# A change to a kernel

A Trainium2 kernel in Tile for eight cores. Each change is traced through the code before it is run; then its result is given, and at the end why.

## The inputs

From the reference program:

~~~python
kernel_name = 'mk_macaron_d1_jaxref_r8_e4ce5d'
~~~

The reference program's inputs, by name, type and shape, before any split over the cores:

~~~text
L0_attn_x: bfloat16 [2, 512, 256]
L0_attn_ln1_g: bfloat16 [256]
L0_attn_ln1_b: bfloat16 [256]
L0_attn_ln2_g: bfloat16 [256]
L0_attn_ln2_b: bfloat16 [256]
L0_attn_tm_decay: bfloat16 [256]
L0_attn_tm_first: bfloat16 [256]
L0_attn_tm_mk: bfloat16 [1, 1, 256]
L0_attn_tm_mv: bfloat16 [1, 1, 256]
L0_attn_tm_mr: bfloat16 [1, 1, 256]
L0_attn_Wk: bfloat16 [256, 256]
L0_attn_Wv: bfloat16 [256, 256]
L0_attn_Wr: bfloat16 [256, 256]
L0_attn_Wo: bfloat16 [256, 256]
L0_attn_cm_mk: bfloat16 [1, 1, 256]
L0_attn_cm_mr: bfloat16 [1, 1, 256]
L0_attn_Wkey: bfloat16 [1024, 256]
L0_attn_Wval: bfloat16 [256, 1024]
L0_attn_Wcr: bfloat16 [256, 256]
L0_ffn_router_w: bfloat16 [8, 256]
L0_ffn_shared_gate: bfloat16 [176, 256]
L0_ffn_shared_up: bfloat16 [176, 256]
L0_ffn_shared_down: bfloat16 [256, 176]
L0_ffn_w_gate: bfloat16 [8, 176, 256]
L0_ffn_w_up: bfloat16 [8, 176, 256]
L0_ffn_w_down: bfloat16 [8, 256, 176]
~~~

## The kernel

This version passes the check below.

~~~python
import concourse.bass as bass
from concourse import mybir
from concourse.libnrt import PhysicalAddress, get_dma_mask_from_physical, logical_to_physical_core_id
BF = mybir.dt.bfloat16
F32 = mybir.dt.float32
ALU = mybir.AluOpType
ACT = mybir.ActivationFunctionType
EPS = 1e-5
NT = 130
T1 = 129
G = 65
LN_SET = "natural_log_exp_and_others"
EXP_SET = "exp_and_others"
def input_shard_spec():
    one = (("core_a", "core_b", "hbm"), None, None)
    return {"L0_ffn_w_down": one, "L0_ffn_w_up": one}
def kernel(tc, ins, outs):
    nc = tc.nc
    out = outs[0]
    with (
        tc.sbuf_pool(name="sb", bufs=1) as sb,
        tc.tile_pool(name="pT", bufs=3, space=bass.MemoryType.PSUM) as ppT,
        tc.tile_pool(name="pG", bufs=2, space=bass.MemoryType.PSUM) as ppG,
        tc.tile_pool(name="pU", bufs=2, space=bass.MemoryType.PSUM) as ppU,
        tc.tile_pool(name="pA", bufs=1, space=bass.MemoryType.PSUM) as ppA,
    ):
        _emit(tc, nc, ins, out, sb, ppT, ppG, ppU, ppA)
def _emit(tc, nc, ins, out, sb, ppT, ppG, ppU, ppA):
    every = sb.tile([128, 8, 256], BF, name="every")
    with tc.manual_schedule():
        _compute(tc, nc, ins, every, sb, ppT, ppG, ppU, ppA)
    nc.sync.dma_start(out=out.rearrange("b t h -> (b t) h").rearrange("(r p) h -> p r h", p=128), in_=every[:])
def _compute(tc, nc, ins, every, sb, ppT, ppG, ppU, ppA):
    V, S, P, PE, SP = nc.vector, nc.scalar, nc.gpsimd, nc.tensor, nc.sync
    x_rows = ins["L0_attn_x"].rearrange("b t h -> (b t) h")
    def T(shape, name, dt=F32):
        return sb.tile(shape, dt, name=name)
    idf = T([128, 128], "idf")
    idb = T([128, 128], "idb", BF)
    wg_n = T([128, 11, 256], "wg_n", BF)
    wu_n = T([88, 2, 256], "wu_n", BF)
    wuT = T([128, 8, 16, 11, 2], "wuT", BF)
    wd_n = T([128, 2, 176], "wd_n", BF)
    wdT = T([128, 11, 256], "wdT", BF)
    sg_n = T([88, 2, 256], "sg_n", BF)
    su_n = T([88, 2, 256], "su_n", BF)
    sd_n = T([128, 2, 176], "sd_n", BF)
    xn = T([G, 2, 256], "xn", BF)
    hm = T([128, 3], "hm")
    rw_n = T([8, 256], "rw_n", BF)
    wg_dr = ins["L0_ffn_w_gate"].rearrange("e i h -> (e i) h").rearrange("(p n) h -> p n h", n=11)
    pid = SP.partition_id()
    S.preload_act_table_set(LN_SET)
    P.memset(idf[:], 1.0)
    P.affine_select(out=idf[:], in_=idf[:], pattern=[[-1, 128]], compare_op=ALU.is_equal, fill=0.0, base=0, channel_multiplier=1)
    V.memset(every[:], 0.0)
    gather = tc.collective(replica_groups=[list(range(8))], shared_outs=[wuT[:], wdT[:], every[:]], sems=3)
    cc = gather.__enter__()
    P.dma_start(out=rw_n[:], in_=ins["L0_ffn_router_w"][:])
    P.dma_start(out=wg_n[:, 3:7], in_=wg_dr[:, 3:7])
    P.dma_start(out=sg_n[:], in_=ins["L0_ffn_shared_gate"].rearrange("(p n) h -> p n h", n=2))
    P.dma_start(out=su_n[:], in_=ins["L0_ffn_shared_up"].rearrange("(p n) h -> p n h", n=2))
    S.dma_start(out=wu_n[:], in_=ins["L0_ffn_w_up"].rearrange("o (k p) h -> p (o k) h", k=2))
    S.dma_start(out=wd_n[:], in_=ins["L0_ffn_w_down"].rearrange("e (p c) i -> p (e c) i", c=2))
    S.dma_start(out=wg_n[:, 0:3], in_=wg_dr[:, 0:3])
    SP.dma_start(out=xn[2:G, 0, :], in_=x_rows[bass.ds(pid * 128, 63), :])
    SP.dma_start(out=xn[0:2, 0, :], in_=x_rows[bass.ds((pid * 128 + 1022) % 1024, 2), :])
    SP.dma_start(out=xn[:, 1, :], in_=x_rows[bass.ds(pid * 128 + 63, 65), :])
    SP.dma_start(out=wg_n[:, 7:11], in_=wg_dr[:, 7:11])
    SP.dma_start(out=sd_n[:], in_=ins["L0_ffn_shared_down"].rearrange("(p c) i -> p c i", c=2))
    PN = ["ln1_g", "ln1_b", "ln2_g", "ln2_b", "tm_mk", "tm_mv", "tm_mr", "cm_mk", "cm_mr"]
    NP = len(PN)
    pr = T([NP, 256], "pr", BF)
    for i, k in enumerate(PN):
        a = ins["L0_attn_" + k]
        SP.dma_start(out=pr[i : i + 1, :], in_=a.rearrange("a b h -> (a b) h") if len(a.shape) == 3 else a[:].unsqueeze(0))
    tfr = T([1, 256], "tfr", BF)
    SP.dma_start(out=tfr[:], in_=ins["L0_attn_tm_first"][:].unsqueeze(0))
    sq_n, sqT = {}, {}
    for k in ("Wk", "Wr", "Wv", "Wo", "Wcr"):
        sq_n[k] = T([128, 2, 256], "n_" + k, BF)
        sqT[k] = T([128, 2, 128, 2], k + "T", BF)
    key_n = T([128, 8, 256], "key_n", BF)
    val_n = T([128, 2, 1024], "val_n", BF)
    for k in ("Wk", "Wr", "Wv", "Wo"):
        SP.dma_start(out=sq_n[k][:], in_=ins["L0_attn_" + k].rearrange("(p c) h -> p c h", c=2))
    SP.dma_start(out=key_n[:], in_=ins["L0_attn_Wkey"].rearrange("(p n) h -> p n h", n=8))
    SP.dma_start(out=sq_n["Wcr"][:], in_=ins["L0_attn_Wcr"].rearrange("(p c) h -> p c h", c=2))
    SP.dma_start(out=val_n[:], in_=ins["L0_attn_Wval"].rearrange("(p c) i -> p c i", c=2))
    wz = T([128, 256], "wz", BF)
    V.memset(wz[:], 0.0)
    epsc = T([128, 2], "epsc")
    V.memset(epsc[:, 0:1], EPS)
    V.memset(epsc[:, 1:2], EPS * EPS)
    ones = T([128, 128], "ones", BF)
    V.memset(ones[:], 1.0 / 256)
    one_r = T([1, T1], "one_r", BF)
    V.memset(one_r[:], 1.0)
    V.tensor_copy(out=idb[:], in_=idf[:])
    hmt = T([128, 8, 3], "hmt")
    V.memset(hmt[:], 1.0)
    V.memset(hmt[:, 0::4, 0], 0.0)
    V.memset(hmt[0:2, 0::4, 1], 0.0)
    vpid = V.partition_id()
    V.tensor_copy(out=hm[:].unsqueeze(1), in_=hmt[:, bass.ds(vpid, 1), :])
    def keep_warm(k, pool=ppT, tag="T"):
        w = pool.tile([128, 256], F32, name="warm", tag=tag)
        for i in range(k):
            PE.matmul(w[:], lhsT=wz[:, 0:128], rhs=wz[:], start=True, stop=True)
    def evac(eng, dst, src, scale=None):
        if eng is V:
            if scale is None:
                V.tensor_copy(out=dst, in_=src)
            else:
                V.tensor_scalar(out=dst, in0=src, scalar1=scale, scalar2=None, op0=ALU.mult)
        else:
            S.activation(out=dst, in_=src, func=ACT.Copy, scale=1.0 if scale is None else scale)
    wgT = T([128, 11, 128, 2], "wgT", BF)
    wuo = T([128, 176, 2], "wuo", BF)
    sT = T([128, 4, 88, 2], "sT", BF)
    sdT = T([88, 2, 2, 128], "sdT", BF)
    wdo = T([128, 2, 2, 88], "wdo", BF)
    wds = T([88, 2, 256], "wds", BF)
    keyT = T([128, 8, 128, 2], "keyT", BF)
    valT = T([128, 4, 2, 128, 2], "valT", BF)
    def words(ap):
        return ap.bitcast(F32)
    def t_w(nats, dst, eng, rows=128, pool=ppT, tag="T"):
        ps = pool.tile([128, 4, 128], F32, name="psW", tag=tag)
        for i, nat in enumerate(nats):
            PE.transpose(out=ps[:, i, 0:rows], in_=nat, identity=idf[0:rows, 0:rows])
        return lambda: evac(eng, dst, ps[:, 0 : len(nats), 0:rows])
    def flat(a):
        return words(a.rearrange("p n q c -> p n (q c)"))
    def t_gu(nat, dst, n0, n1, eng):
        return t_w([words(nat[:, n, :]) for n in range(n0, n1)], flat(dst[:, n0:n1]), eng)
    def t_sh(eng):
        return t_w([words(nat[:, n, :]) for nat in (sg_n, su_n) for n in range(2)], flat(sT[:]), eng, 88)
    def t_down():
        for c in range(2):
            V.tensor_copy(out=wdo[:, c].rearrange("p k (j n) -> p k j n", n=11), in_=wd_n[:, c].rearrange("p (j k n) -> p k j n", k=2, n=11))
        ps = ppG.tile([88, 2, 256], BF, name="psD", tag="G")
        for k in range(2):
            for c in range(2):
                PE.transpose(out=ps[:, k, c * 128 : (c + 1) * 128], in_=wdo[:, c, k, :], identity=idb[:])
        S.activation(out=wds[:], in_=ps[:], func=ACT.Copy, scale=0.25)
    def t_up():
        ps = ppA.tile([128, 2, 88], F32, name="psU", tag="a0")
        for k in range(2):
            PE.transpose(out=ps[:, k, :], in_=words(wu_n[:, k, :]), identity=idf[0:88, 0:88])
        S.activation(out=words(wuo[:].rearrange("p i c -> p (i c)")), in_=ps[:].rearrange("p k i -> p (k i)"), func=ACT.Copy)
    def send_up():
        inc = cc.remote_dma_broadcast_einops(wuT[:].rearrange("p e j n c -> p e (j n c)"), wuo[:].rearrange("p i c -> p (i c)"), remote_sem=cc.sems[1], repeat="R p f -> S p R f")
        cc.wait_inc(cc.sems[1], inc, acquire=[wuT[:]])
    def send_down():
        inc = 0
        for k in range(2):
            inc += cc.remote_dma_broadcast_einops(wdT[k::2], wds[:, k, :], remote_sem=cc.sems[0], repeat="R (j n) f -> S (R j) n f", sizes={"n": 11})
        cc.wait_inc(cc.sems[0], inc, acquire=[wdT[:]])
    def t_sd(eng):
        ps = ppT.tile([128, 8, 128], BF, name="psT", tag="T")
        for n in range(2):
            for c in range(2):
                PE.transpose(out=ps[0:88, n * 2 + c, :], in_=sd_n[:, c, n::2], identity=idb[:])
        return lambda: evac(eng, sdT[:].rearrange("p n c q -> p (n c) q"), ps[0:88, 0:4, :], scale=0.25)
    def down_w(n):
        return wdT[:, n, :] if n < 11 else sdT[:, n - 11].rearrange("p c q -> p (c q)")
    def t_sq(k, eng):
        return t_w([words(sq_n[k][:, n, :]) for n in range(2)], flat(sqT[k][:]), eng)
    def t_key(h, eng):
        return t_w([words(key_n[:, n, :]) for n in range(h * 4, h * 4 + 4)], flat(keyT[:, h * 4 : h * 4 + 4]), eng)
    def t_val(h, eng):
        nats = [words(val_n[:, c, :])[:, m::4] for m in (2 * h, 2 * h + 1) for c in range(2)]
        return t_w(nats, flat(valT[:, 2 * h : 2 * h + 2].rearrange("p m c q e -> p (m c) q e")), eng)
    hid1 = T([128, 13, NT], "hid1", BF)
    hid2 = T([128, 13, 128], "hid2", BF)
    tnh = T([128, 13, NT], "tnh", BF)
    class Hidden:
        def __init__(self, n0, n1, z, t, hid):
            self.n0, self.n1, self.z, self.t, self.hid = n0, n1, z, t, hid
            self.p = 88 if n0 >= 11 else 128
        def w(self, up, n):
            if n >= 11:
                return sT[:, 2 * up + n - 11]
            if up:
                return wuT[:, :, :, n, :].rearrange("p e j c -> p (e j) c")
            return wgT[:, n]
        def mm(self, up):
            pool, tag = (ppU, "U") if up else (ppG, "G")
            ps = pool.tile([128, 512 // self.t, self.t], F32, name="up" if up else "gp", tag=tag)
            for n in range(self.n0, self.n1):
                for c in range(2):
                    PE.matmul(ps[0 : self.p, n - self.n0, :], lhsT=self.w(up, n)[:, :, c], rhs=self.z(c), start=(n == self.n0 and c == 0), stop=(n == self.n1 - 1 and c == 1), skip_group_check=True)
            return ps[0 : self.p, 0 : self.n1 - self.n0, :]
        def gate(self):
            self.g = self.mm(0)
        def up(self):
            self.u = self.mm(1)
        def tanh(self):
            self.th = tnh[0 : self.p, self.n0 : self.n1, 0 : self.t]
            S.activation(out=self.th, in_=self.g, func=ACT.Tanh, scale=0.5)
        def glu(self):
            self.hd = self.hid[0 : self.p, self.n0 : self.n1, :]
            V.scalar_tensor_tensor(out=self.hd, in0=self.th, scalar=1.0, in1=self.u, op0=ALU.add, op1=ALU.mult)
        def comb(self, cc, eng):
            eng.tensor_tensor(out=self.hd, in0=self.hd, in1=cc.unsqueeze(1).to_broadcast([128, self.n1 - self.n0, self.t]), op=ALU.mult)
    st = T([G, 2, 6], "st")
    mv = T([G, 2, 2], "mv")
    l0 = T([G, 2], "l0")
    r0 = T([G, 2], "r0")
    rm0 = T([G, 2], "rm0")
    m256 = T([G, 2], "m256")
    zt = T([G, 2, 256], "zt", BF)
    idm = T([G, G], "idm", BF)
    idh = T([128, 128], "idh", BF)
    id2 = T([128, 128], "id2", BF)
    rwb = T([128, 8, 2], "rwb", BF)
    xT = T([128, NT, 2], "xT", BF)
    zb1 = T([128, NT, 2], "zb1", BF)
    def t_x(nat, name):
        ps = ppA.tile([128, 2, G], F32, name=name, tag="a0")
        for g in (0, 1):
            PE.transpose(out=ps[:, g, :], in_=words(nat[:, g, :]), identity=idf[0:G, 0:G])
        return ps[:].rearrange("p g t -> p (g t)")
    keep_warm(11)
    t_up()
    send_up()
    t_down()
    send_down()
    keep_warm(3)
    xps = t_x(xn, "xps")
    for g in (0, 1):
        V.bn_stats(out=st[:, g, :], in_=xn[:, g, :])
        V.bn_aggr(out=mv[:, g, :], in_=st[:, g, :])
    e_g0 = t_gu(wg_n, wgT, 0, 3, S)
    S.activation(out=l0[:], in_=mv[:, :, 1], func=ACT.Ln, bias=epsc[0:G, 0:1])
    S.activation(out=r0[:], in_=l0[:], func=ACT.Exp, scale=-0.5)
    V.tensor_copy(out=words(xT[:].rearrange("p t c -> p (t c)")), in_=xps)
    V.tensor_scalar(out=m256[:], in0=mv[:, :, 0], scalar1=-256.0, scalar2=None, op0=ALU.mult)
    e_g0()
    S.preload_act_table_set(EXP_SET)
    rps = ppU.tile([128, 8], F32, name="rps", tag="U")
    PE.transpose(out=rps[:], in_=words(rw_n[:]), identity=idf[0:8, 0:8])
    e_g1 = t_gu(wg_n, wgT, 3, 7, V)
    V.tensor_tensor(out=rm0[:], in0=r0[:], in1=hm[0:G, 1:3], op=ALU.mult)
    for g in (0, 1):
        V.tensor_scalar(out=zt[:, g, :], in0=xn[:, g, :], scalar1=mv[:, g, 0:1], scalar2=rm0[:, g : g + 1], op0=ALU.subtract, op1=ALU.mult)
    V.tensor_copy(out=words(rwb[:].rearrange("p e c -> p (e c)")), in_=rps[:])
    P.tensor_scalar(out=idm[:], in0=idb[0:G, 0:G], scalar1=hm[0:G, 1:2], scalar2=None, op0=ALU.mult)
    P.tensor_scalar(out=idh[:], in0=idb[:], scalar1=0.5, scalar2=None, op0=ALU.mult)
    P.tensor_scalar(out=id2[:], in0=idb[:], scalar1=2.0, scalar2=None, op0=ALU.mult)
    keep_warm(3)
    zps = t_x(zt, "zps")
    e_g2 = t_gu(wg_n, wgT, 7, 11, S)
    e_g2()
    V.tensor_copy(out=words(zb1[:].rearrange("p t c -> p (t c)")), in_=zps)
    e_g1()
    def bcast8(a, p, gs):
        return a.to_broadcast([p, gs, 8])
    H = [Hidden(n0, n1, lambda c: zb1[:, :, c], NT, hid1) for n0, n1 in ((0, 3), (3, 6), (6, 9), (9, 11), (11, 13))]
    lc = T([G, 2, 8], "lc")
    mx = T([G, 2, 8], "mx")
    ls = T([G, 2, 8], "ls")
    sl = T([G, 2, 8], "sl")
    ex = T([G, 2, 8], "ex")
    sm = T([G, 2], "sm")
    H[0].gate()
    H[0].tanh()
    lg1 = ppU.tile([128, 3, 8], F32, name="lg1", tag="U")
    for c in range(2):
        PE.matmul(lg1[:, 2, :], lhsT=ones[:], rhs=rwb[:, :, c], start=(c == 0), stop=False, skip_group_check=True)
    for g in range(2):
        for c in range(2):
            PE.matmul(lg1[0:G, g, :], lhsT=xT[:, g * G : (g + 1) * G, c], rhs=rwb[:, :, c], start=False, stop=(g == 1 and c == 1), skip_group_check=True)
    for g in range(2):
        V.tensor_scalar(out=lc[:, g, :], in0=lg1[0:G, 2, :], scalar1=m256[:, g : g + 1], scalar2=None, op0=ALU.mult)
    V.tensor_tensor(out=lc[:], in0=lc[:], in1=lg1[0:G, 0:2, :], op=ALU.add)
    H[1].gate()
    H[1].tanh()
    for g in range(2):
        V.max(out=mx[:, g, :], in_=lc[:, g, :])
    H[0].up()
    V.tensor_tensor(out=ls[:], in0=lc[:], in1=bcast8(mx[:, :, 0:1], G, 2), op=ALU.subtract)
    V.tensor_tensor(out=sl[:], in0=lc[:], in1=bcast8(mx[:, :, 1:2], G, 2), op=ALU.is_ge)
    H[0].glu()
    H[1].up()
    for g in range(2):
        S.activation(out=ex[:, g, :], in_=ls[:, g, :], func=ACT.Exp, scale=r0[:, g : g + 1], accum_out=sm[:, g : g + 1])
    H[2].gate()
    H[2].tanh()
    H[1].glu()
    e_s = t_sh(S)
    e_s()
    V.reciprocal(out=sm[:], in_=sm[:])
    V.tensor_tensor(out=ex[:], in0=ex[:], in1=sl[:], op=ALU.mult)
    cb1 = T([G, 2, 8, 16], "cb1", BF)
    for g in range(2):
        V.tensor_scalar(out=cb1[:, g], in0=ex[:, g].unsqueeze(2).to_broadcast([G, 8, 16]), scalar1=sm[:, g : g + 1], scalar2=None, op0=ALU.mult)
    H[3].gate()
    H[3].tanh()
    H[2].up()
    c1p = ppT.tile([128, NT], F32, name="c1p", tag="T")
    for g in range(2):
        PE.matmul(c1p[:, g * G : (g + 1) * G], lhsT=cb1[:, g].rearrange("p e q -> p (e q)"), rhs=idb[0:G, 0:G], start=(g == 0), stop=(g == 1), skip_group_check=True)
    H[2].glu()
    c1 = T([128, NT], "c1", BF)
    V.tensor_copy(out=c1[:], in_=c1p[:])
    H[4].gate()
    H[4].tanh()
    H[0].comb(c1[:], P)
    H[3].up()
    e_sd = t_sd(S)
    e_sd()
    H[1].comb(c1[:], V)
    H[3].glu()
    H[4].up()
    H[2].comb(c1[:], V)
    H[3].comb(c1[:], V)
    H[4].glu()
    d1 = ppA.tile([128, 2, NT], F32, name="d1", tag="a0")
    for g in range(2):
        for c in range(2):
            PE.matmul(d1[:, c, g * G : (g + 1) * G], lhsT=xn[:, g, c::2], rhs=idm[:] if g == 0 else idb[0:G, 0:G], start=(g == 0 and c == 0), stop=False, skip_group_check=True)
    for c in range(2):
        PE.matmul(d1[:, c, :], lhsT=idh[:], rhs=zb1[:, :, c], start=False, stop=False, skip_group_check=True)
    S.preload_act_table_set(LN_SET)
    def down1(ns):
        for n in ns:
            for c in range(2):
                p = 88 if n >= 11 else 128
                PE.matmul(d1[:, c, :], lhsT=down_w(n)[:, c * 128 : (c + 1) * 128], rhs=hid1[0:p, n, :], start=False, stop=(n == 12 and c == 1), skip_group_check=True)
    down1((3, 4, 5, 0, 1, 2, 6, 7, 8, 9, 10, 11, 12))
    pf = T([128, 2, NP], "pf")
    nb = T([128, 2, 2], "nb")
    hm1 = T([128, 1], "hm1")
    def bc2(r, t):
        return r.unsqueeze(1).to_broadcast([128, 2, t])
    def mean_mm(sp, src):
        for c in range(2):
            PE.matmul(sp, lhsT=ones[:], rhs=src[:, c, :], start=(c == 0), stop=(c == 1))
    def spread(j, t, name):
        w = T([128, 2, t], name, BF)
        P.tensor_copy(out=w[:], in_=pf[:, :, j : j + 1].to_broadcast([128, 2, t]))
        return w
    def scale_shift(dg, r, i, t, k, name):
        h = T([128, 2, t], name, BF)
        hh = T([128, 2, k], name + "h")
        V.tensor_tensor(out=h[:, :, k:t], in0=dg[:, :, k:t], in1=bc2(r[:, k:t], t - k), op=ALU.mult)
        P.tensor_tensor(out=hh[:], in0=dg[:, :, 0:k], in1=bc2(r[:, 0:k], k), op=ALU.mult)
        P.tensor_tensor(out=h[:, :, 0:k], in0=hh[:], in1=nb[:, :, i : i + 1].to_broadcast([128, 2, k]), op=ALU.add)
        dh = T([128, 2, t - 1], name + "d", BF)
        V.tensor_tensor(out=dh[:], in0=h[:, :, 1:t], in1=h[:, :, 0 : t - 1], op=ALU.subtract)
        return h, dh
    def mix(dh, m, t, name, eng=V):
        u = T([128, 2, t], name, BF)
        eng.tensor_tensor(out=u[:], in0=dh[:, :, 0:t], in1=m[:, :, 0:t], op=ALU.mult)
        return u
    def proj(ps, wT, n0, nb_, src, t, start=False, stop=False):
        for hc in range(2):
            for j in range(nb_):
                PE.matmul(ps[:, j, :], lhsT=wT[:, n0 + j, :, hc], rhs=src[:, hc, 0:t], start=(start and j == 0 and hc == 0), stop=(stop and j == nb_ - 1 and hc == 1), skip_group_check=True)
    pps = ppT.tile([128, 16], F32, name="pps", tag="T")
    PE.transpose(out=pps[:, 0:NP], in_=words(pr[:]), identity=idf[0:NP, 0:NP])
    d1b = T([128, 2, NT], "d1b", BF)
    sq1 = T([128, 2, NT], "sq1", BF)
    V.tensor_copy(out=pf[:], in_=pps[:, 0:NP].bitcast(BF).rearrange("p (n c) -> p c n", c=2))
    g1t = spread(0, NT, "g1t")
    P.tensor_scalar(out=hm1[:], in0=hm[:, 0:1], scalar1=-1.0, scalar2=None, op0=ALU.add)
    for i in range(2):
        P.tensor_scalar(out=nb[:, :, i], in0=pf[:, :, 1 + 2 * i], scalar1=hm1[:, 0:1], scalar2=None, op0=ALU.mult)
    b1t = spread(1, T1, "b1t")
    mkt = spread(4, T1, "mkt")
    mrt = spread(6, T1, "mrt")
    mvt = spread(5, T1, "mvt")
    V.tensor_copy(out=d1b[:], in_=d1[:])
    V.tensor_tensor(out=sq1[:], in0=d1b[:], in1=d1b[:], op=ALU.mult)
    e_k = t_sq("Wk", S)
    e_r = t_sq("Wr", V)
    spm = ppG.tile([128, NT], F32, name="spm", tag="G")
    spq = ppU.tile([128, NT], F32, name="spq", tag="U")
    mean_mm(spm[:], d1b)
    e_k()
    e_r()
    m2 = T([128, NT], "m2")
    S.activation(out=m2[:], in_=spm[:], func=ACT.Square)
    mean_mm(spq[:], sq1)
    e_v = t_sq("Wv", S)
    e_o = t_sq("Wo", S)
    e_v()
    va = T([128, NT], "va")
    V.tensor_tensor(out=va[:], in0=spq[:], in1=m2[:], op=ALU.subtract)
    lv = T([128, 2, NT], "lv")
    rc = T([128, NT], "rc", BF)
    ry = T([128, NT], "ry")
    S.activation(out=lv[:, 0, :], in_=va[:], func=ACT.Ln, scale=1.0 + EPS, bias=epsc[:, 1:2])
    S.activation(out=rc[:], in_=lv[:, 0, :], func=ACT.Exp, scale=-0.5)
    S.activation(out=lv[:, 1, :], in_=va[:], func=ACT.Ln, bias=epsc[:, 0:1])
    S.activation(out=ry[:], in_=lv[:, 1, :], func=ACT.Exp, scale=-0.5)
    S.preload_act_table_set(EXP_SET)
    e_o()
    dc1 = T([128, 2, NT], "dc1", BF)
    dg1 = T([128, 2, NT], "dg1", BF)
    V.tensor_tensor(out=dc1[:], in0=d1b[:], in1=bc2(spm[:], NT), op=ALU.subtract)
    V.tensor_tensor(out=dg1[:], in0=dc1[:], in1=g1t[:], op=ALU.mult)
    kp = ppG.tile([128, 2, T1], F32, name="kp", tag="G")
    rp = ppU.tile([128, 2, T1], F32, name="rp", tag="U")
    vp = ppG.tile([128, 2, T1], F32, name="vp", tag="G")
    for j in range(2):
        PE.matmul(kp[:, j, :], lhsT=tfr[0:1, j::2], rhs=one_r[:], start=(j == 0), stop=False, skip_group_check=True)
    proj(kp, sqT["Wk"], 0, 2, b1t, T1)
    proj(rp, sqT["Wr"], 0, 2, b1t, T1, start=True)
    proj(vp, sqT["Wv"], 0, 2, b1t, T1, start=True)
    h1, dh1 = scale_shift(dg1, rc, 0, NT, 2, "h1")
    keep_warm(2)
    proj(kp, sqT["Wk"], 0, 2, h1, T1)
    proj(rp, sqT["Wr"], 0, 2, h1, T1)
    uk = mix(dh1, mkt, T1, "uk")
    uv = mix(dh1, mvt, T1, "uv", P)
    ur = mix(dh1, mrt, T1, "ur")
    proj(kp, sqT["Wk"], 0, 2, uk, T1, stop=True)
    proj(rp, sqT["Wr"], 0, 2, ur, T1, stop=True)
    proj(vp, sqT["Wv"], 0, 2, h1, T1)
    proj(vp, sqT["Wv"], 0, 2, uv, T1, stop=True)
    nm = T([128, 2, T1], "nm")
    V.tensor_scalar(out=nm[:], in0=kp[:], scalar1=1e38, scalar2=0.0, op0=ALU.add, op1=ALU.min)
    e2 = T([128, 2, T1], "e2", BF)
    e2r = T([128, 2, T1], "e2r", BF)
    ev = T([128, 2, T1], "ev", BF)
    tr = T([128, 2, T1], "tr")
    S.activation(out=tr[:], in_=rp[:], func=ACT.Tanh, scale=0.5)
    S.activation(out=e2[:], in_=nm[:], func=ACT.Exp)
    S.activation(out=e2r[:], in_=nm[:], func=ACT.Exp, scale=-1.0)
    e_key0 = t_key(0, S)
    e_key0()
    S.preload_act_table_set(LN_SET)
    y = T([128, 2, T1], "y", BF)
    P.tensor_tensor(out=y[:], in0=dc1[:, :, 1:NT], in1=bc2(ry[:, 1:NT], T1), op=ALU.mult)
    g2t = spread(2, T1, "g2t")
    b2t = spread(3, T1, "b2t")
    mxt = spread(7, 128, "mxt")
    mct = spread(8, 128, "mct")
    qv = T([128, 2, T1], "qv", BF)
    V.scalar_tensor_tensor(out=qv[:], in0=tr[:], scalar=1.0, in1=vp[:], op0=ALU.add, op1=ALU.mult)
    V.tensor_tensor(out=ev[:], in0=qv[:], in1=e2[:], op=ALU.mult)
    s1 = T([128, 2, T1], "s1", BF)
    V.tensor_tensor(out=s1[:], in0=ev[:], in1=e2r[:], op=ALU.mult)
    e_key1 = t_key(1, V)
    d2 = ppU.tile([128, 2, T1], F32, name="d2", tag="U")
    for c in range(2):
        PE.matmul(d2[:, c, :], lhsT=id2[:], rhs=y[:, c, :], start=(c == 0), stop=False, skip_group_check=True)
    keep_warm(2)
    for c in range(2):
        for ci in range(2):
            PE.matmul(d2[:, c, :], lhsT=sqT["Wo"][:, c, :, ci], rhs=s1[:, ci, :], start=False, stop=(c == 1 and ci == 1), skip_group_check=True)
    e_key1()
    d2b = T([128, 2, T1], "d2b", BF)
    sq2 = T([128, 2, T1], "sq2", BF)
    V.tensor_scalar(out=d2b[:], in0=d2[:], scalar1=0.5, scalar2=None, op0=ALU.mult)
    V.tensor_tensor(out=sq2[:], in0=d2b[:], in1=d2b[:], op=ALU.mult)
    spm2 = ppG.tile([128, T1], F32, name="spm2", tag="G")
    spq2 = ppU.tile([128, T1], F32, name="spq2", tag="U")
    e_cr = t_sq("Wcr", V)
    keep_warm(2)
    mean_mm(spm2[:], d2b)
    m22 = T([128, T1], "m22")
    S.activation(out=m22[:], in_=spm2[:], func=ACT.Square)
    mean_mm(spq2[:], sq2)
    e_cr()
    va2 = T([128, T1], "va2")
    r2 = T([128, T1], "r2", BF)
    V.tensor_tensor(out=va2[:], in0=spq2[:], in1=m22[:], op=ALU.subtract)
    S.activation(out=va2[:], in_=va2[:], func=ACT.Ln, bias=epsc[:, 0:1])
    S.activation(out=r2[:], in_=va2[:], func=ACT.Exp, scale=-0.5)
    S.preload_act_table_set(EXP_SET)
    dc2 = T([128, 2, T1], "dc2", BF)
    dg2 = T([128, 2, T1], "dg2", BF)
    V.tensor_tensor(out=dc2[:], in0=d2b[:], in1=bc2(spm2[:], T1), op=ALU.subtract)
    V.tensor_tensor(out=dg2[:], in0=dc2[:], in1=g2t[:], op=ALU.mult)
    rs = ppA.tile([128, 256], F32, name="rs", tag="a0")
    for c in range(2):
        for i, (b, o) in enumerate(((d1b, 2), (d2b, 1))):
            PE.matmul(rs[:, c * 128 : (c + 1) * 128], lhsT=b[:, c, o : o + 128], rhs=idb[:], start=(c == 0 and i == 0), stop=(c == 1 and i == 1), skip_group_check=True)
    e_val0 = t_val(0, S)
    e_val1 = t_val(1, V)
    KG = ((0, 4), (4, 6), (6, 8))
    kkp = [p.tile([128, 4, 128], F32, name="kkp", tag=t) for p, t in ((ppG, "G"), (ppT, "T"), (ppG, "G"))]
    crp = ppU.tile([128, 256], F32, name="crp", tag="U")
    def proj_cr(src, start=False, stop=False):
        for hc in range(2):
            PE.matmul(crp[:], lhsT=src[:, hc, 0:128], rhs=sqT["Wcr"][:, :, :, hc].rearrange("p n q -> p (n q)"), start=(start and hc == 0), stop=(stop and hc == 1))
    for (n0, n1), ps in zip(KG, kkp):
        proj(ps, keyT, n0, n1 - n0, b2t, 128, start=True)
    proj_cr(b2t, start=True)
    h2, dh2 = scale_shift(dg2, r2, 1, T1, 1, "h2")
    e_val0()
    ukk = mix(dh2, mxt, 128, "ukk")
    ucr = mix(dh2, mct, 128, "ucr", P)
    e_val1()
    kk = T([128, 8, 128], "kk", BF)
    tk = T([128, 8, 128], "tk", BF)
    proj(kkp[0], keyT, 0, 4, h2, 128)
    proj(kkp[1], keyT, 4, 2, h2, 128)
    proj(kkp[0], keyT, 0, 4, ukk, 128, stop=True)
    proj(kkp[2], keyT, 6, 2, h2, 128)
    proj(kkp[1], keyT, 4, 2, ukk, 128, stop=True)
    proj(kkp[2], keyT, 6, 2, ukk, 128, stop=True)
    proj_cr(h2)
    proj_cr(ucr, stop=True)
    for (n0, n1), ps in zip(KG, kkp):
        S.activation(out=tk[:, n0:n1], in_=ps[:, 0 : n1 - n0], func=ACT.Tanh, scale=0.5)
    tcr = T([128, 256], "tcr")
    S.activation(out=tcr[:], in_=crp[:], func=ACT.Tanh, scale=0.5)
    S.preload_act_table_set(LN_SET)
    kvp = ppU.tile([128, 256], F32, name="kvp", tag="U")
    for (n0, n1), ps in zip(KG, kkp):
        V.scalar_tensor_tensor(out=kk[:, n0:n1], in0=tk[:, n0:n1], scalar=1.0, in1=ps[:, 0 : n1 - n0], op0=ALU.add, op1=ALU.mult)
        for n in range(n0, n1):
            PE.matmul(kvp[:], lhsT=kk[:, n, :], rhs=valT[:, n // 2, :, :, n % 2].rearrange("p c q -> p (c q)"), start=(n == 0), stop=(n == 7))
    skv = T([128, 256], "skv")
    x3 = T([128, 256], "x3")
    st3 = T([128, 2, 6], "st3")
    mv3 = T([128, 2], "mv3")
    hs = [slice(0, 128), slice(128, 256)]
    for q in hs:
        V.scalar_tensor_tensor(out=skv[:, q], in0=tcr[:, q], scalar=1.0, in1=kvp[:, q], op0=ALU.add, op1=ALU.mult)
    for q in hs:
        V.scalar_tensor_tensor(out=x3[:, q], in0=skv[:, q], scalar=0.25, in1=rs[:, q], op0=ALU.mult, op1=ALU.add)
    keep_warm(20)
    for i, q in enumerate(hs):
        V.bn_stats(out=st3[:, i, :], in_=x3[:, q])
    V.bn_aggr(out=mv3[:], in_=st3[:].rearrange("p a b -> p (a b)"))
    l3 = T([128, 1], "l3")
    r3 = T([128, 1], "r3")
    S.activation(out=l3[:], in_=mv3[:, 1:2], func=ACT.Ln, bias=epsc[:, 0:1])
    S.activation(out=r3[:], in_=l3[:], func=ACT.Exp, scale=-0.5)
    S.preload_act_table_set(EXP_SET)
    z3 = T([128, 256], "z3", BF)
    V.tensor_scalar(out=z3[:], in0=x3[:], scalar1=mv3[:, 0:1], scalar2=r3[:, 0:1], op0=ALU.subtract, op1=ALU.mult)
    zp3 = ppT.tile([128, 2, 128], BF, name="zp3", tag="T")
    for c in range(2):
        PE.transpose(out=zp3[:, c, :], in_=z3[:, c * 128 : (c + 1) * 128], identity=idb[:])
    z3T = T([128, 2, 128], "z3T", BF)
    V.tensor_copy(out=z3T[:], in_=zp3[:])
    hz = T([128, 256], "hz")
    xz = T([128, 256], "xz")
    P.tensor_scalar(out=hz[:], in0=z3[:], scalar1=0.5, scalar2=None, op0=ALU.mult)
    P.tensor_tensor(out=xz[:], in0=hz[:], in1=x3[:], op=ALU.add)
    H = [Hidden(n0, n1, lambda c: z3T[:, c, :], 128, hid2) for n0, n1 in ((0, 4), (4, 8), (8, 11), (11, 13))]
    op = ppA.tile([128, 256], F32, name="op", tag="a0")
    def down2(ns):
        for n in ns:
            p = 88 if n >= 11 else 128
            PE.matmul(op[:], lhsT=hid2[0:p, n, :], rhs=down_w(n), start=(n == 4), stop=(n == 12))
    lg2 = ppT.tile([128, 8], F32, name="lg2", tag="T")
    for c in range(2):
        PE.matmul(lg2[:], lhsT=z3T[:, c, :], rhs=rwb[:, :, c], start=(c == 0), stop=(c == 1))
    H[0].gate()
    H[0].up()
    mx2 = T([128, 8], "mx2")
    nb2 = T([128, 1], "nb2")
    sl2 = T([128, 8], "sl2")
    ex2 = T([128, 8], "ex2")
    sm2 = T([128, 1], "sm2")
    V.max(out=mx2[:], in_=lg2[:])
    V.tensor_scalar(out=nb2[:], in0=mx2[:, 0:1], scalar1=-1.0, scalar2=None, op0=ALU.mult)
    V.tensor_scalar(out=sl2[:], in0=lg2[:], scalar1=mx2[:, 1:2], scalar2=None, op0=ALU.is_ge)
    H[0].tanh()
    S.activation(out=ex2[:], in_=lg2[:], func=ACT.Exp, bias=nb2[:, 0:1], accum_out=sm2[:, 0:1])
    H[1].gate()
    H[1].up()
    H[0].glu()
    V.reciprocal(out=sm2[:], in_=sm2[:])
    V.scalar_tensor_tensor(out=ex2[:], in0=ex2[:], scalar=sm2[:, 0:1], in1=sl2[:], op0=ALU.mult, op1=ALU.mult)
    cb2 = T([128, 8, 16], "cb2", BF)
    V.tensor_copy(out=cb2[:], in_=ex2[:].unsqueeze(2).to_broadcast([128, 8, 16]))
    H[1].tanh()
    c2p = ppT.tile([128, 128], F32, name="c2p", tag="T")
    c2 = T([128, 128], "c2", BF)
    H[2].gate()
    PE.matmul(c2p[:], lhsT=cb2[:].rearrange("p e q -> p (e q)"), rhs=idb[:], start=True, stop=True)
    H[1].glu()
    S.copy(out=c2[:], in_=c2p[:])
    H[2].tanh()
    H[0].comb(c2[:], P)
    H[2].up()
    H[3].gate()
    H[3].tanh()
    H[1].comb(c2[:], V)
    H[2].glu()
    H[3].up()
    H[2].comb(c2[:], V)
    H[3].glu()
    down2((4, 5, 6, 7))
    down2((0, 1, 2, 3))
    down2((8, 9, 10))
    down2((11, 12))
    mine = T([128, 256], "mine", BF)
    V.tensor_tensor(out=mine[:].rearrange("p (q c) -> p c q", c=2), in0=op[:].rearrange("p (c q) -> p c q", c=2), in1=xz[:].rearrange("p (c q) -> p c q", c=2), op=ALU.add)
    for arm in tc.SwitchCoreId([mybir.EngineType.Pool]):
        rank = arm.logical % 8
        node = arm.node_id_4
        chip = [logical_to_physical_core_id(arm.logical - rank + r, node, trn_type="TRN2") for r in range(8)]
        masks = [get_dma_mask_from_physical(core, chip[0]) for core in chip]
        to = PhysicalAddress.from_phys(chip[0], node_id=node)
        cc.remote_dma(every[:, rank, :], mine[:], remote_sem=cc.sems[2], pid=to.pnc, routing_id=to.rid, dma_engine_mask=masks[rank])
        if rank == 0:
            cc.wait_inc(cc.sems[2], sum(bin(m).count("1") for m in masks), acquire=[every[:]])
    gather.__exit__(None, None, None)
~~~

## The check

Each version is built for the chip and then run in the instruction-level simulator with its race detector on. The run must end, and the outputs must be finite and agree with the reference within bounds. A version can fail by a data race, a semaphore race, a deadlock, NaN or inf, wrong values, a read of memory that it has not written, or a refusal by the build. The simulator fills memory that was never written with NaN and refuses most reads of bytes that still belong to an earlier tile. Tile gives a tile its slot at its first write; tiles of one tag take their slots in the order in which the code first writes them, while other ready work may be reordered; a deadlock over slots is found when the kernel is built. The race detector takes semaphore waits and drains, with what follows from them, as order. Queue order serves between TensorE's matmuls and transposes, except in the row-tile case below; on another engine it does not order a compute instruction's write after an earlier compute instruction's read, whatever the distance. It also counts as data races, when nothing orders them, two engines on one PSUM bank and 32-partition quadrant, reads included; two matmuls from different row tiles of one tiling mode into one bank and quadrant; and two Pool instructions in which different Q7 cores both read or both write the same 16 partitions, the cores being counted from each operand's start partition. A wait on an engine's compute instruction covers its earlier compute instructions. Most reads of SBUF or PSUM bytes last written under another tensor's name are refused, padding included.

## Change 1, to the kernel above

~~~diff
--- before.py
+++ after.py
@@ -26,10 +26,13 @@
     ):
         _emit(tc, nc, ins, out, sb, ppT, ppG, ppU, ppA)
 def _emit(tc, nc, ins, out, sb, ppT, ppG, ppU, ppA):
-    every = sb.tile([128, 8, 256], BF, name="every")
+    every = [sb.tile(s, BF, name=f"every{i}")[:] for i, s in enumerate(([128, 4, 256], [64, 4, 256], [64, 4, 256]))]
     with tc.manual_schedule():
         _compute(tc, nc, ins, every, sb, ppT, ppG, ppU, ppA)
-    nc.sync.dma_start(out=out.rearrange("b t h -> (b t) h").rearrange("(r p) h -> p r h", p=128), in_=every[:])
+    rows = out.rearrange("b t h -> (b t) h").rearrange("(r p) h -> p r h", p=128)
+    nc.sync.dma_start(out=rows[:, 0:4], in_=every[0])
+    nc.scalar.dma_start(out=rows[0:64, 4:8], in_=every[1])
+    nc.sync.dma_start(out=rows[64:128, 4:8], in_=every[2])
 def _compute(tc, nc, ins, every, sb, ppT, ppG, ppU, ppA):
     V, S, P, PE, SP = nc.vector, nc.scalar, nc.gpsimd, nc.tensor, nc.sync
     x_rows = ins["L0_attn_x"].rearrange("b t h -> (b t) h")
@@ -53,8 +56,7 @@
     S.preload_act_table_set(LN_SET)
     P.memset(idf[:], 1.0)
     P.affine_select(out=idf[:], in_=idf[:], pattern=[[-1, 128]], compare_op=ALU.is_equal, fill=0.0, base=0, channel_multiplier=1)
-    V.memset(every[:], 0.0)
-    gather = tc.collective(replica_groups=[list(range(8))], shared_outs=[wuT[:], wdT[:], every[:]], sems=3)
+    gather = tc.collective(replica_groups=[list(range(8))], shared_outs=[wuT[:], wdT[:], *every], sems=5)
     cc = gather.__enter__()
     P.dma_start(out=rw_n[:], in_=ins["L0_ffn_router_w"][:])
     P.dma_start(out=wg_n[:, 3:7], in_=wg_dr[:, 3:7])
@@ -602,7 +604,11 @@
         chip = [logical_to_physical_core_id(arm.logical - rank + r, node, trn_type="TRN2") for r in range(8)]
         masks = [get_dma_mask_from_physical(core, chip[0]) for core in chip]
         to = PhysicalAddress.from_phys(chip[0], node_id=node)
-        cc.remote_dma(every[:, rank, :], mine[:], remote_sem=cc.sems[2], pid=to.pnc, routing_id=to.rid, dma_engine_mask=masks[rank])
+        near = rank < 4
+        for k in (0,) if near else (1, 2):
+            rows = mine[:] if near else mine[64 * (k - 1) : 64 * k]
+            cc.remote_dma(every[k][:, rank % 4, :], rows, remote_sem=cc.sems[2 + k], pid=to.pnc, routing_id=to.rid, dma_engine_mask=masks[rank])
         if rank == 0:
-            cc.wait_inc(cc.sems[2], sum(bin(m).count("1") for m in masks), acquire=[every[:]])
+            for k, senders in enumerate((masks[0:4], masks[4:8], masks[4:8])):
+                cc.wait_inc(cc.sems[2 + k], sum(bin(m).count("1") for m in senders), acquire=[every[k]])
     gather.__exit__(None, None, None)
~~~

### Trace

1. The diff, hunk by hunk.
 - `_emit`: `every` becomes a list of three APs over SBUF tiles `every0` [128, 4, 256], `every1` [64, 4, 256] and `every2` [64, 4, 256], all BF. The single output DMA becomes three: SP for `rows[:, 0:4]`, Activation for `rows[0:64, 4:8]`, SP for `rows[64:128, 4:8]`.
 - `_compute`, setup: `V.memset(every[:], 0.0)` is removed. `shared_outs` takes `*every`, and `sems` goes from 3 to 5.
 - The `SwitchCoreId` arms: one `remote_dma` for ranks 0 to 3 (k = 0), two for ranks 4 to 7 (k = 1, 2), on `cc.sems[2 + k]`. Rank 0 waits three times.
 - No PSUM bank or pool tag is touched.

2. Shapes and space. `every` was 8 × 256 × 2 = 4096 bytes per partition. Each new tile is 4 × 256 × 2 = 2048 bytes, and a tile of 64 partitions still reserves its bytes on every partition, so the sum is 6144. The growth is 2 KiB, and the largest tiles printed (`wg_n`, `wuT`, `wdT`, `wgT` at 5632 bytes each) leave the pool far from about 208 KiB. Space closes.

3. Do the list elements behave as the later code uses them? Each is `sb.tile(...)[:]`, an AP. `every[k][:, rank % 4, :]` slices it to [128, 256] for k = 0 and to [64, 256] for k = 1, 2. `acquire=[every[k]]` and `in_=every[0]` receive the same kind of object as the earlier `every[:]`. The name `rows` in `_compute` is local and does not meet the one in `_emit`. Closed.

4. The send loop by hand.
 - Rank 0: `near` is true, k = 0, `rows = mine[:]`, destination `every[0][:, 0, :]`, semaphore 2.
 - Rank 3: k = 0, destination slot 3, semaphore 2.
 - Rank 4: k = 1 sends `mine[0:64]` to `every[1][:, 0, :]` on semaphore 3; k = 2 sends `mine[64:128]` to `every[2][:, 0, :]` on semaphore 4.
 - Rank 7: the same with slot 3.
 Source partitions 64 to 127 land in destination partitions 0 to 63 for k = 2. This is a DMA, not a lane-locked engine instruction, and both operands have 64 rows in dim 0. The operands are legal. The destination slots are disjoint between ranks, so no two senders write the same bytes.

5. The semaphore counts. The former wait was the sum of the popcounts of all eight masks, each `remote_dma` giving one increment per engine of its mask. Now semaphore 2 receives `masks[0:4]`, semaphore 3 receives `masks[4:8]`, and semaphore 4 receives `masks[4:8]`. The three waits sum exactly those lists.
 Could 64 rows use fewer engines than the mask has and leave a wait short? The Trainium skill's DMA page gives k as the largest divisor up to 16 of the slowest dims; 64 is a multiple of 16, as 128 is, and for SWDGE all 16 engines post whatever the shape. How a mask narrows that is not printed, but the split of 64 is no worse than that of 128 for any power of two up to 16. No shortage shows.

6. Can one wait be met by another transfer's increments? Each destination tile has its own semaphore, and each wait asks for the full total of its four senders. An intermediate value never releases a read. Semaphores 0 and 1 stay with the weight broadcasts. `sems=5` gives indices 0 to 4, and the highest used is `2 + 2`. Closed.

7. Deadlock. Rank 0's arm first issues its own send, then waits on 2, 3 and 4. The arms of ranks 1 to 7 hold only sends and no `wait_inc`. There is no cycle. Rank 0 waits on semaphores 3 and 4 without sending on them itself; the body of `wait_inc` is not printed, so nothing more can be said of that.

8. The output mapping. `rows[p, r, h]` is row r × 128 + p. `every0` slot r goes to `rows[:, r]` for r from 0 to 3. `every1` slot s holds rank 4 + s, partitions 0 to 63, and goes to `rows[0:64, 4 + s]`. `every2` slot s goes to `rows[64:128, 4 + s]`. Every row of core 0's output is written once, and the three DMAs write disjoint DRAM, so their order is free. Each DMA depends on the `acquire` of its own tile. On core 0 the values match those of the former layout.

9. Who writes `every0`, `every1` and `every2` before the output DMAs read them, on each core? The target of all sends is `to = PhysicalAddress.from_phys(chip[0], ...)`, with `chip[0]` the core of rank 0. On core 0 the four slots of each tile are filled: 4 × 256 elements over 128, 64 and 64 partitions, all of it. On core 1 the arm runs `cc.remote_dma(every[0][:, 1, :], mine[:], ...)`, whose bytes land on core 0, not core 1. The same holds for cores 2 to 7.

10. Does some other instruction write these tiles on cores 1 to 7? The only local writer was `V.memset(every[:], 0.0)`, which the diff removes. `shared_outs=[wuT[:], wdT[:], *every]` names the tiles as destinations but moves no data. `wuT` and `wdT` differ: `remote_dma_broadcast_einops` runs on every core towards all of them, so each core receives full copies without a memset. The `every` tiles receive nothing outside core 0.

11. Do cores 1 to 7 read them? The three output DMAs stand in `_emit`, outside `SwitchCoreId`, so each core issues them. Core 1 reads `every0` [128, 4, 256], all never written there, then `every1` and `every2`. Formerly the same read on core 1 returned zeros. Now it meets memory in the simulator's initial NaN state and copies it to that core's `out`.

12. Could that be harmless because only core 0's output counts? The former version put zeros in `out` on cores 1 to 7 and passed, so those outputs are evidently not compared as values. That leaves a way to pass if neither the unwritten read nor NaN in those outputs is examined. The printed check lists a read of memory that the version has not written as a failure in itself, with no exception by core.

13. Weighing. Layout, counts, semaphores and DRAM mapping hold for core 0. The fault met first is at the output DMAs on cores 1 to 7, which read tiles with no writer left once the memset is gone; it is certain on every schedule. NaN in those cores' outputs would follow from the same read. The forecast is a failure by a read of never-written memory, with some doubt over whether the other cores' outputs are examined.

Verdict before the run: it reads memory that it has not written, or goes out of bounds (chance of passing: 23 in 100).

### Result

The version read memory that it had not written, or went out of bounds.

~~~text
concourse.bass_interp.WorkerFailure: Worker process crashed during simulation: 2 (exit code 1), 3 (exit code 1), 4 (exit code 1), 5 (exit code 1), 6 (exit code 1), 7 (exit code 1), 8 (exit code 1)
Worker 2 raised RuntimeError: Attempt to read data for sbuf tensor every0_109 (id: 6) accessed memory that's uninitialized
(The other workers' errors are in this exception's `raised`, and on stderr.)
~~~

## Trying a fix

Steps 9 to 11 found this fault: the message names `every0_109`, the tile of the first output DMA, in workers 2 to 8, the seven cores whose `every` tiles lost their only writer with `V.memset(every[:], 0.0)`. A repair has to zero all three tiles.

~~~diff
--- before.py
+++ after.py
@@ -57,4 +57,6 @@
     P.memset(idf[:], 1.0)
     P.affine_select(out=idf[:], in_=idf[:], pattern=[[-1, 128]], compare_op=ALU.is_equal, fill=0.0, base=0, channel_multiplier=1)
+    for e in every:
+        V.memset(e, 0.0)
     gather = tc.collective(replica_groups=[list(range(8))], shared_outs=[wuT[:], wdT[:], *every], sems=5)
     cc = gather.__enter__()
~~~

Each tile gets a full local write on every core before the collective opens, where the former memset stood, so the seven cores read zeros and the sends to core 0 stay behind the zeroing. No space or count changes. The remaining risk is a second fault in the split sends that the crash hid, such as 64 rows giving fewer increments than the waits on semaphores 3 and 4 announce. The former layout makes that unlikely. Chance of passing: 87 in 100.

The patched version passed the check.

The run confirms that zeroing the three tiles on every core closes the fault, and that no hidden fault in the split sends or their counts was reported; it was not run on a chip. The patch cures the fault and keeps the split, but gives up the removal of the memset, which core 0 does not need for its values. The printed message names `every0_109` for worker 2 alone; for workers 3 to 8 it gives only the exit code, and that they met the same read is inferred from the code they share. "A repair has to zero all three tiles" is too strong: keeping the output reads off the seven other cores would also remove the unwritten read, though it would leave their `out` unwritten.

## Why change 1 failed

The rule that decides the case comes from the check: a DMA's read of SBUF memory that the version has not written fails, on whichever core it runs. Before the change, `V.memset(every[:], 0.0)` protected the output read on the seven cores that receive no sends, and gave zeros in their `out`.

On a chip, not run, the read would copy whatever the SBUF held into the seven other outputs. Core 0's result would be unaffected. Both passing versions leave zeros in those seven outputs, so the check does not need the result there. Whether anything else uses them is not printed.

The trace in hindsight. The forecast was right, and steps 9 to 11 decided it. The result settles the doubt in step 12: the unwritten read is refused on the other cores too. Step 11's "copies it to that core's `out`" does not happen in the simulator, which stops at the read itself.

Step 7 is false in "Rank 0's arm first issues its own send, then waits on 2, 3 and 4". `wait_inc` executes nothing by default; the later DMAs reading the acquired tiles wait. No deadlock results either way.

The counts recompute: 6144 bytes against 4096, sems 2 to 4 of five, and mask lists of four senders each. Step 5 rested partly on the unprinted treatment of masks; the patched version keeps those counts and passes.

To carry over. When a change deletes a memset of a buffer that remote sends fill on one core only, check which cores execute the reads of that buffer: a read outside the core switch runs on cores that received nothing.
